# A change to a kernel

A Trainium2 kernel in raw Bass. Each change is traced through the code before it is run; then its result is given, and at the end why.

## The inputs

From the reference program:

~~~python
kernel_name = 'mk_flamingo_gated_d2_seqx_r8_6f0e6f'
~~~

The reference program's inputs, by name, type and shape:

~~~text
x: float32 [16, 128, 256]
ctx_2048: float32 [16, 128, 256]
mask_Bx1x2048_fk1: float32 [16, 1, 256]
g_xattn: float32 [2]
g_ffn: float32 [2]
L0_xattn_Wq: float32 [128, 128]
L0_xattn_bq: float32 [128]
L0_xattn_Wk: float32 [128, 128]
L0_xattn_bk: float32 [128]
L0_xattn_Wv: float32 [128, 128]
L0_xattn_bv: float32 [128]
L0_ffn_router_weight: float32 [8, 256]
L0_ffn_gate_up_proj: float32 [8, 352, 256]
L0_ffn_down_proj: float32 [8, 256, 176]
L0_ffn_sh_gate_w: float32 [704, 256]
L0_ffn_sh_up_w: float32 [704, 256]
L0_ffn_sh_down_w: float32 [256, 704]
L0_ffn_shared_gate_w: float32 [1, 256]
L1_xattn_Wq: float32 [256, 2048]
L1_xattn_Wk: float32 [256, 512]
L1_xattn_Wv: float32 [256, 512]
L1_xattn_Wo: float32 [2048, 256]
L1_xattn_q_norm_w: float32 [128]
L1_xattn_k_norm_w: float32 [128]
L1_ffn_w_gate: float32 [1024, 256]
L1_ffn_w_up: float32 [1024, 256]
L1_ffn_w_down: float32 [256, 1024]
~~~

## The kernel

This version passes the check below. Parts that the changes do not touch are left out, as marked.

~~~python
from contextlib import ExitStack
import numpy as np
import concourse.bass as bass
from concourse import mybir
F32 = mybir.dt.float32
F32R = mybir.dt.float32r
BF16 = mybir.dt.bfloat16
ALU = mybir.AluOpType
ACT = mybir.ActivationFunctionType
AX = mybir.AxisListType
B, S, D = 16, 128, 256
P = 128
# ... lines 13 to 20 left out
ROUND = 12582912.0
class Batch:
    def __init__(self, number, half, parity):
        self.number, self.half, self.parity = number, half, parity
    def plus(self, n):
        parity = self.parity + n
        return Batch(self.number + n, self.half + parity // 2, parity % 2)
def fixed(n):
    return Batch(n, n // 2, n % 2)
def wait(engine, semaphore, value):
    if isinstance(value, int) and value <= 0:
        return
    engine.wait_ge(semaphore, value)
def paired_loop(engine, first, last, step):
    with engine.Fori(first // 2, last // 2) as half:
        for parity in range(2):
            step(Batch(half * 2 + parity, half, parity))
def attention0(nc, ctx_mem, shared, x, ctx, mask, wq, wk, wv, bq, bk, bv, consts):
    xres, ident, gates = shared["x"], shared["ident"], shared["gates"]
    def sb(name, shape, dt=F32):
        return ctx_mem.enter_context(nc.sbuf_tensor(name, shape, dt))
# ... lines 42 to 57 left out
    xn = sb("a_xn", [P, D])
# ... lines 59 to 88 left out
    with nc.Block() as block:
        @block.sync
        def _(sp):
# ... lines 92 to 131 left out
            def step(b):
                load(b.plus(2))
                distribute(b.plus(1))
            for n in range(2):
                step(fixed(n))
            paired_loop(sp, 2, B - 2, step)
            distribute(fixed(B - 1))
        @block.tensor
        def _(pe):
            def project_qk(b):
# ... lines 142 to 145 left out
                nc.tensor.matmul(misc[:, 0:D], w_sb[:, 0, :], xn[:], start=True, stop=True)
# ... lines 147 to 211 left out
            def step(b, one=True, two=True):
                done = 0
                for tile, halves in zip(range(1, 7), (0, 3, 3, 3, 3, 4)):
                    turn = [halves // 3, halves // 3, halves - halves // 3 * 2] if one else [0] * 3
                    pass2(b, tile)
                    if two and tile == 1:
                        project_qk(b.plus(2))
                    if not one and tile == 5:
                        wait(pe, s["bit_sums"], 4)
                        nc.tensor.matmul(misc[:, 0:3], ones[:], bit_sum[:], start=True, stop=True).then_inc(s["bit_mean"], 1)
                    if one and tile == 2:
                        project_v(b.plus(1), int(two))
                    for part in range(3):
                        for _ in range(turn[part]):
                            pass1(b.plus(1), done)
                            done += 1
                        if part < 2:
                            weigh(b, tile - 1, part)
                pass2(b, 7)
                for k in range(2):
                    weigh(b, 6, k)
                    if one and k == 0:
                        transpose_max(b.plus(1), int(two))
                if one:
                    pass2(b.plus(1), 0)
                for k in range(2):
                    weigh(b, 7, k)
            for n in range(2):
                step(fixed(n))
            paired_loop(pe, 2, B - 2, step)
# ... lines 242 to 244 left out
        def _(dve):
# ... lines 246 to 264 left out
            def normalise(b):
                wait(dve, s["qk_psum"], b.number)
                nc.vector.tensor_scalar(xn[:], xres[:, b.number, :], mv[:, b.number, 0:1],
                                        rstd[:, bass.ds(b.number, 1)],
                                        ALU.subtract, ALU.mult).then_inc(s["xn_ready"], 1)
            def full_qk(b):
                wait(dve, s["qk_psum"], b.number + 1)
                wait(dve, s["split_done"], 2 * b.number)
                for i in range(2):
                    nc.vector.scalar_tensor_tensor(full[i][:], misc[:, i * D:(i + 1) * D], bias[:, i:i + 1],
                                                   maskb[:, b.number, :], ALU.add, ALU.mult).then_inc(s["full_done"], 1)
# ... lines 276 to 292 left out
            def value_bias(b):
                wait(dve, s["v_psum"], b.number + 1)
                wait(dve, s["vst_ready"], 4 * b.number)
                nc.vector.tensor_tensor(vt[:], misc[:, 0:D].rearrange("p (c n) -> p c n", c=2),
                                        bv_row[:].unsqueeze(1).broadcast_to([P, 2, P]), ALU.add).then_inc(s["vt_ready"], 1)
# ... lines 298 to 309 left out
            def finish(b):
# ... lines 311 to 316 left out
                nc.vector.tensor_tensor(xres[:, b.number, :], xres[:, b.number, :], tmp[:], ALU.add).then_inc(s["fin_done"], 1)
# ... lines 318 to 334 left out
            def step(b, one=True, two=True, before=True):
                def reduce(first, last):
                    if one:
                        for half in range(first, last):
                            reduce_max(b.plus(1), half)
                if two:
                    normalise(b.plus(2))
                if one:
                    stack_k(b.plus(1))
                if two:
                    full_qk(b.plus(2))
                    split_qk(b.plus(2))
                reduce(0, 3)
                if one:
                    value_bias(b.plus(1))
                reduce(3, 6)
                if before:
                    inverse(b.plus(-1))
                reduce(6, 9)
                if before:
                    finish(b.plus(-1))
                reduce(9, 16)
            step(fixed(0), before=False)
            step(fixed(1))
            paired_loop(dve, 2, B - 2, step)
# ... lines 360 to 363 left out
            for i in range(3):
                nc.vector.tensor_reduce(bit_sum[:, i:i + 1], bit_f[:, i, :], AX.X, ALU.add,
# ... lines 366 to 375 left out
            for i in range(3):
                dve.wait_ge(s["bit_chain"], i + 3)
                nc.vector.tensor_scalar(bit_f[:, i, :], bit_f[:, i, :], -1.0, ROUND,
                                        ALU.max, ALU.add).then_inc(s["bit_chain"], 1)
            for i in range(3):
                dve.wait_ge(s["bit_chain"], i + 6)
                nc.vector.tensor_scalar(shared["bit_w"][i][:], bit_f[:, i, :], ROUND, None, ALU.subtract)
# ... lines 383 to 385 left out
        def _(act):
# ... lines 387 to 395 left out
            def shift(b):
                wait(act, s["mt_ready"], b.number + 1)
                nc.scalar.activation(qst[b.parity][96:96 + HEADS0, :, :],
                                     misc[0:HEADS0, 0:D].unsqueeze(1).broadcast_to([HEADS0, GROUPS, D]),
# ... lines 400 to 421 left out
            def step(b, one=True, before=True):
                for tile in range(8):
                    exps(b, tile)
                    if before and tile == 0:
                        evacuate(b.plus(-1))
                    if one and tile == 0:
                        stack_q(b.plus(1))
                if one:
                    shift(b.plus(1))
            step(fixed(0), before=False)
            step(fixed(1))
            paired_loop(act, 2, B - 2, step)
# ... lines 434 to 437 left out
        def _(pool):
            def settle():
                pool.nop(nofuse=True)
            def mask_rows(b):
# ... lines 442 to 445 left out
                settle()
                for g in range(GROUPS):
                    nc.gpsimd.tensor_scalar(krep[96:128, g, :], mrow[b.parity][96:128, :],
                                            cst[96:128, C_KA:C_KA + 1], cst[96:128, C_KB + g:C_KB + g + 1],
                                            ALU.mult, ALU.add).then_inc(s["q3_krep"], 1)
                wait(pool, s["q_stacked"], b.number)
                wait(pool, s["q3_krep"], 4 * (b.number + 1))
                settle()
                nc.gpsimd.tensor_scalar(qrep[96:128, :, :],
                                        mrow[b.parity][96:128, :].unsqueeze(1).broadcast_to([32, GROUPS, D]),
                                        cst[96:128, C_QA:C_QA + 1], cst[96:128, C_QB:C_QB + 1],
                                        ALU.mult, ALU.add).then_inc(s["q3_qrep"], 1)
            def stack_k(b):
# ... lines 459 to 461 left out
                settle()
# ... lines 463 to 465 left out
            def place_v(b):
# ... lines 467 to 470 left out
                settle()
                for c in range(2):
                    for half in range(2):
                        first = vst[b.parity][:, c, 8 * half:8 * half + 8, :]
                        flat = first.rearrange("p h n -> p (h n)")
                        out = bass.AP(flat.tensor, flat.offset + 64 * half, [list(flat.ap[0]), [P + 8, 8], [1, 8]])
# ... lines 477 to 496 left out
            def step(b):
                stack_k(b.plus(1))
                place_v(b.plus(1))
                mask_rows(b.plus(2))
            for n in range(2):
                step(fixed(n))
            paired_loop(pool, 2, B - 2, step)
            stack_k(fixed(B - 1))
            place_v(fixed(B - 1))
TILES, GROUPS_OF_TILES = 4, 4
TOK = TILES * S
EXPERTS = 8
# ... lines 509 to 511 left out
def mixture(nc, mem, shared, weights, router, select, rank):
    xres, ident, gates, stats = shared["x"], shared["ident"], shared["gates"], shared["stats"]
    def sb(name, shape, dt=F32):
        return mem.enter_context(nc.sbuf_tensor("m_" + name, shape, dt))
# ... lines 516 to 527 left out
    xn = sb("xn", [P, TILES, D])
# ... lines 529 to 550 left out
    names = """in0 stage0 stage1 stage2 stage3 eps_done aggr sqrt_done rstd_done sel_done hi_w lo_w
# ... lines 552 to 556 left out
    with nc.Block() as block:
# ... lines 558 to 566 left out
        def _(pe):
            def transpose_x(n, kc):
# ... lines 569 to 574 left out
                for t in range(TILES):
                    last = nc.tensor.transpose(misc[:, t * S:(t + 1) * S], xn[:, t, kc * P:(kc + 1) * P], ident[:])
# ... lines 577 to 583 left out
            def transpose_logits(n):
                wait(pe, s["logit_read"], n + 1)
                pe.nop(nofuse=True)
# ... lines 587 to 676 left out
        def _(dve):
            def normalise(n):
                wait(dve, s["tr_ready"], 2 * n)
                for t in range(TILES):
                    b = TILES * n + t
                    nc.vector.tensor_scalar(xn[:, t, :], xres[:, b, :], mv[:, b, 0:1], rstd[:, bass.ds(b, 1)],
# ... lines 683 to 693 left out
            def route_a(n):
# ... lines 695 to 698 left out
                chain(nc.vector.tensor_tensor(e[:, :, 0:EXPERTS], logits[:, :, 0:EXPERTS],
                                              r1[:].unsqueeze(2).broadcast_to([P, TILES, EXPERTS]), ALU.subtract), base + 2)
                chain(nc.vector.tensor_scalar(e[:, :, EXPERTS:], logits[:, :, EXPERTS:EXPERTS + 1], -1.0, None, ALU.mult), base + 3)
            def pick(base, src, w):
                wide = [P, TILES, EXPERTS]
                chain(nc.vector.tensor_reduce(r1[:], src, AX.X, ALU.max), base + 1)
                chain(nc.vector.tensor_tensor(w[:], src, r1[:].unsqueeze(2).broadcast_to(wide), ALU.is_equal), base + 2)
                chain(nc.vector.tensor_tensor(w[:], w[:], rank_sb[:], ALU.mult), base + 3)
                chain(nc.vector.tensor_reduce(r1[:], w[:], AX.X, ALU.max), base + 4)
                chain(nc.vector.tensor_tensor(w[:], w[:], r1[:].unsqueeze(2).broadcast_to(wide), ALU.is_equal), base + 5)
            def route_b(n):
# ... lines 710 to 714 left out
                ins = nc.vector.scalar_tensor_tensor(w2[:], w1[:], -4.0, probs, ALU.mult, ALU.add)
                chain(ins, base + 9)
                wide = [P, TILES, EXPERTS]
                chain(nc.vector.tensor_reduce(r1[:], w2[:], AX.X, ALU.max), base + 10)
                chain(nc.vector.tensor_tensor(w2[:], w2[:], r1[:].unsqueeze(2).broadcast_to(wide), ALU.is_equal), base + 11)
                chain(nc.vector.tensor_tensor(w2[:], w2[:], rank_sb[:], ALU.mult), base + 12)
                chain(nc.vector.tensor_reduce(r1[:], w2[:], AX.X, ALU.max), base + 13)
                chain(nc.vector.tensor_tensor(w2[:], w2[:], r1[:].unsqueeze(2).broadcast_to(wide), ALU.is_equal), base + 14)
                chain(nc.vector.tensor_tensor(w1[:], w1[:], w2[:], ALU.add), base + 15)
# ... lines 724 to 727 left out
            def route_c(n):
                base = COMB * n
                wide = [P, TILES, EXPERTS]
                probs = e[:, :, 0:EXPERTS]
                chain2(nc.vector.tensor_tensor(w1[:], w1[:], probs, ALU.mult), base + 1)
                chain2(nc.vector.tensor_reduce(r1[:], w1[:], AX.X, ALU.add), base + 2)
                chain2(nc.vector.reciprocal(r1[:], r1[:]), base + 3)
                chain2(nc.vector.tensor_tensor(comb_f[:, :, 0:EXPERTS], w1[:],
                                               r1[:].unsqueeze(2).broadcast_to(wide), ALU.mult), base + 4)
                chain2(nc.vector.tensor_scalar(e[:, :, EXPERTS:], e[:, :, EXPERTS:], 1.0, None, ALU.add), base + 5)
# ... lines 738 to 761 left out
            def add_y(n, half):
                wait(dve, s["y_ready"], 2 * n + half + 1)
                tiles = xres[:, bass.ds(TILES * n + 2 * half, 2), :].rearrange("p t d -> p (t d)")
                nc.vector.scalar_tensor_tensor(tiles, misc[:], gates[:, 2:3], tiles, ALU.mult,
                                               ALU.add).then_inc(s["y_read"], 1)
# ... lines 767 to 795 left out
            last.then_inc(s["aggr"], 1)
            dve.wait_ge(s["in0"], 48)
            nc.vector.tensor_copy(select_r[:], select_f[:]).then_inc(s["sel_done"], 1)
            dve.wait_ge(s["sqrt_done"], 1)
# ... lines 800 to 816 left out
        def _(act):
# ... lines 818 to 870 left out
            act.wait_ge(s["aggr"], 1)
            act.wait_ge(s["eps_done"], 1)
            nc.scalar.activation(rstd[:], mv[:, :, 1], ACT.Sqrt, bias=eps[:, 0:1]).then_inc(s["sqrt_done"], 1)
# ... lines 874 to 886 left out
KV, HPK = 4, 4
# ... lines 888 to 890 left out
def attention1(nc, mem, shared, weights, norm_w, ctx):
    xres, ident, gates, stats = shared["x"], shared["ident"], shared["gates"], shared["stats"]
    def sb(name, shape, dt=F32):
        return mem.enter_context(nc.sbuf_tensor("c_" + name, shape, dt))
# ... lines 895 to 904 left out
    half_neg = sb("half_neg", [P, KV])
    cbuf = [sb(f"ctx{i}", [P, D]) for i in range(2)]
    xn = sb("xn", [P, D])
# ... lines 908 to 912 left out
    rms = sb("rms", [P, 5 * KV])
# ... lines 914 to 930 left out
    names = """in0 stage0 stage1 hi_w lo_w eps_done aggr sqrt_done rstd_done wqk_done ctx_in0 ctx_in1 xn_done
        x_tr x_hi x_lo pj_ready sq_done ssq_done ms_done rms_done mul_done v_read kt_tr kt_read qt_tr qt_read
# ... lines 933 to 937 left out
    def spread(ap):
        return ap.unsqueeze(2).broadcast_to([P, 4, 128])
    with nc.Block() as block:
        @block.sync
        def _(sp):
            def step(b):
                wait(sp, s["x_tr"], b.number - 1)
                sp.dma_start(cbuf[b.parity][:], ctx[b.number]).then_inc(s[f"ctx_in{b.parity}"], 16)
# ... lines 946 to 952 left out
            paired_loop(sp, 2, B, step)
        @block.tensor
        def _(pe):
            def transpose_in(b):
# ... lines 957 to 960 left out
                for src, at in ((xn, 0), (cbuf[b.parity], 2)):
# ... lines 962 to 965 left out
            def project(a, c):
# ... lines 967 to 974 left out
                for kc in range(2):
                    row = kc + (2 if c < 2 else 0)
# ... lines 977 to 981 left out
                    nc.tensor.matmul(pj[c % 2][:], in_hi[:, row, :], wh, start=kc == 0, stop=False)
                    nc.tensor.matmul(pj[c % 2][:], in_hi[:, row, :], wl, start=False, stop=False)
                    last = nc.tensor.matmul(pj[c % 2][:], in_lo[:, row, :], wh, start=False, stop=kc == 1)
# ... lines 985 to 1096 left out
            paired_loop(pe, 2, B - 2, step)
# ... lines 1098 to 1100 left out
        def _(dve):
            def normalise(b):
                wait(dve, s["x_tr"], b.number)
                nc.vector.tensor_scalar(xn[:], xres[:, b.number, :], mv[:, b.number, 0:1], rstd[:, bass.ds(b.number, 1)],
# ... lines 1105 to 1110 left out
            def sum_squares(a, k):
                wait(dve, s["sq_done"], 5 * a.number + k + 1)
                nc.vector.tensor_reduce(ssq[:, 4 * k:4 * k + 4], heads(sq[k % 2][:]),
                                        AX.X, ALU.add).then_inc(s["ssq_done"], 1)
            def scale(a, k):
                wait(dve, s["rms_done"], 5 * a.number + k + 1)
# ... lines 1117 to 1123 left out
                nc.vector.tensor_tensor(heads(dst[:]), heads(pj[bank][:]), spread(rms[:, 4 * k:4 * k + 4]),
# ... lines 1125 to 1137 left out
            def total(b, i):
                wait(dve, s["exp_done"], 4 * b.number + i + 1)
                nc.vector.tensor_reduce(tot[:, 4 * i:4 * i + 4], heads(probs[i][:]), AX.X, ALU.add).then_inc(s["sum_done"], 1)
# ... lines 1141 to 1146 left out
            def add_out(b):
                wait(dve, s["out_ready"], 4 * b.number + 4)
                nc.vector.scalar_tensor_tensor(xres[:, b.number, :], out[:, 0:D], gates[:, 1:2], xres[:, b.number, :],
                                               ALU.mult, ALU.add).then_inc(s["x_done"], 1)
                wait(dve, s["x_done"], b.number + 1)
                nc.vector.bn_stats(stats[:, b.number, :], xres[:, b.number, :])
            def step(b, do_b=True, do_a=True, do_x=True):
                a = b.plus(1)
                if do_a:
                    sum_squares(a, 0)
                if do_b:
                    shift(b, 0)
                if do_a:
                    scale(a, 0)
                if do_b:
                    total(b, 0)
                    shift(b, 1)
                if do_a:
                    evacuate_k(a)
                    sum_squares(a, 1)
                if do_b:
                    total(b, 1)
                    shift(b, 2)
                if do_a:
                    scale(a, 1)
                    sum_squares(a, 2)
                if do_b:
                    total(b, 2)
                    split_out(b, 0)
                if do_a:
                    scale(a, 2)
                    sum_squares(a, 3)
                if do_b:
                    shift(b, 3)
                    split_out(b, 1)
                    total(b, 3)
                if do_a:
                    scale(a, 3)
                    sum_squares(a, 4)
                if do_b:
                    split_out(b, 2)
                if do_x:
                    normalise(b.plus(2))
                if do_a:
                    scale(a, 4)
                if do_x:
                    split_in(b.plus(2))
                if do_b:
                    split_out(b, 3)
                    add_out(b)
            nc.vector.memset(eps[:], LN_EPS).then_inc(s["eps_done"], 1)
            nc.vector.memset(half_neg[:], -0.5).then_inc(s["eps_done"], 1)
            for b in range(B):
                last = nc.vector.bn_aggr(mv[:, b, :], stats[:, b, :])
            last.then_inc(s["aggr"], 1)
# ... lines 1202 to 1204 left out
            dve.wait_ge(s["sqrt_done"], 1)
# ... lines 1206 to 1216 left out
            paired_loop(dve, 2, B - 2, step)
# ... lines 1218 to 1220 left out
        def _(act):
# ... lines 1222 to 1251 left out
            def step(b, do_b=True, do_a=True, do_x=True):
                a = b.plus(1)
                if do_a:
                    square(a, 0)
                if do_b:
                    exp(b, 0)
                if do_a:
                    values(a)
                if do_b:
                    exp(b, 1)
                if do_a:
                    square(a, 1)
                if do_b:
                    evacuate_p(b, 0)
                if do_a:
                    square(a, 2)
                if do_b:
                    exp(b, 2)
                    evacuate_p(b, 1)
                    split_out(b, 0)
                if do_a:
                    evacuate_q(a, 0)
                    square(a, 3)
                if do_b:
                    exp(b, 3)
                    split_out(b, 1)
                    evacuate_p(b, 2)
                if do_a:
                    evacuate_q(a, 1)
                    square(a, 4)
                if do_b:
                    split_out(b, 2)
                    evacuate_p(b, 3)
                if do_a:
                    evacuate_q(a, 2)
                if do_x:
                    split_in(b.plus(2))
                if do_b:
                    split_out(b, 3)
                if do_a:
                    evacuate_q(a, 3)
            act.wait_ge(s["aggr"], 1)
            act.wait_ge(s["eps_done"], 1)
            nc.scalar.activation(rstd[:], mv[:, :, 1], ACT.Sqrt, bias=eps[:, 0:1]).then_inc(s["sqrt_done"], 1)
            step(fixed(-2), do_b=False, do_a=False)
            for j in range(PIECES):
                wait(act, s[f"stage{j % 2}"], 16 * (j // 2 + 1))
                copy(w_hi[:, j, :], stage[j % 2][:]).then_inc(s["hi_w"], 1)
            step(fixed(-1), do_b=False)
            for n in range(2):
                step(fixed(n))
            paired_loop(act, 2, B - 2, step)
            step(fixed(B - 2), do_x=False)
            step(fixed(B - 1), do_a=False, do_x=False)
        @block.gpsimd
        def _(pool):
            def settle():
                pool.nop(nofuse=True)
            def root(a, k):
                n = 5 * a.number + k
                cols = slice(4 * k, 4 * k + 4)
                wait(pool, s["ssq_done"], n + 1)
                settle()
                nc.gpsimd.tensor_scalar(ms[:, cols], ssq[:, cols], 1.0 / HD1, RMS_EPS, ALU.mult, ALU.add).then_inc(s["ms_done"], 1)
                wait(pool, s["ms_done"], n + 1)
                settle()
                nc.gpsimd.tensor_tensor(rms[:, cols], ms[:, cols], half_neg[:], ALU.pow).then_inc(s["rms_done"], 1)
            def norm(b, i):
                wait(pool, s["inv_done"], 4 * b.number + i + 1)
                settle()
                nc.gpsimd.tensor_tensor(heads(probs[i][:]), heads(probs[i][:]), spread(inv[:, 4 * i:4 * i + 4]),
                                        ALU.mult).then_inc(s["norm_done"], 1)
            def step(b, do_b=True, do_a=True):
                for i in range(4):
                    if do_a:
                        root(b.plus(1), i)
                    if do_b:
                        norm(b, i)
                if do_a:
                    root(b.plus(1), 4)
            pool.wait_ge(s["eps_done"], 2)
            step(fixed(-1), do_b=False)
            for n in range(2):
                step(fixed(n))
            paired_loop(pool, 2, B - 2, step)
            step(fixed(B - 2))
            step(fixed(B - 1), do_a=False)
HCH = FF // P
def bitlinear(nc, mem, shared, out):
    xres, gates, stats = shared["x"], shared["gates"], shared["stats"]
    ident_f = shared["ident"]
    def sb(name, shape, dt=F32):
        return mem.enter_context(nc.sbuf_tensor("d_" + name, shape, dt))
    def ps(name, cols, dt=F32):
        return mem.enter_context(nc.psum_tensor("d_" + name, [P, cols], dt))
    wq = shared["bit_w"]
    wmean = shared["bit_mean"]
# ... lines 1349 to 1354 stand in the diff
    xn = sb("xn", [P, B, D])
    amax = sb("amax", [P, B])
    qs = sb("qs", [P, B])
    unit = sb("unit", [P, B])
    gate_a = sb("gate_a", [P, B])
    up_a = sb("up_a", [P, B])
    down_a = sb("down_a", [P, B])
    xq = sb("xq", [P, B, D], BF16)
    xq_t = [sb(f"xq_t{i}", [P, 2, P], BF16) for i in range(2)]
    sg = [sb(f"sg{i}", [P, FF]) for i in range(2)]
    h = [sb(f"h{i}", [P, FF]) for i in range(2)]
    hs = sb("hs", [P, FF])
    sq = sb("sq", [P, FF])
    ssq = sb("ssq", [P, 2])
    hms = sb("hms", [P, 2])
    hr = sb("hr", [P, 2])
    hmax = sb("hmax", [P, B])
    hunit = sb("hunit", [P, B])
    hqs = sb("hqs", [P, B])
    hq = [sb(f"hq{i}", [P, FF], BF16) for i in range(2)]
    hq_t = [sb(f"hq_t{i}", [P, FF], BF16) for i in range(2)]
    g_ps = ps("g", FF)
    u_ps = ps("u", FF)
# ... lines 1378 to 1384 stand in the diff
    with nc.Block() as block:
        @block.sync
        def _(sp):
            def store(b):
                wait(sp, s["x_done"], b.number + 1)
                sp.dma_start(out[b.number], xres[:, b.number, :]).then_inc(s["stored"], 16)
            for n in range(2):
                store(fixed(n))
            paired_loop(sp, 2, B, store)
            sp.wait_ge(s["stored"], 16 * B)
# ... lines 1395 to 1400 stand in the diff
                last.then_inc(s["xt_ready"], 1)
            def gate_up(b):
                wait(pe, s["xt_read"], b.number + 1)
                for i, (bank, free, ready) in enumerate(((g_ps, "silu_done", "g_ready"), (u_ps, "h_done", "u_ready"))):
                    wait(pe, s[free], b.number)
                    for half in range(2):
                        for kc in range(2):
                            last = nc.tensor.matmul(bank[:, half * 512:(half + 1) * 512], xq_t[b.parity][:, kc, :],
                                                    wq[i][:, kc * FF + half * 512:kc * FF + (half + 1) * 512],
                                                    start=kc == 0, stop=kc == 1)
                    last.then_inc(s[ready], 1)
            def transpose_h(b):
                wait(pe, s["hq_done"], b.number + 1)
                wait(pe, s["ht_read"], b.number)
                for c in range(HCH):
                    last = nc.tensor.transpose(h_tr[:, c * P:(c + 1) * P], hq[b.parity][:, c * P:(c + 1) * P], ident[:])
                last.then_inc(s["ht_ready"], 1)
            def down(b):
                wait(pe, s["ht_read"], b.number + 1)
                wait(pe, s["x_done"], b.number)
                for c in range(HCH):
                    last = nc.tensor.matmul(y_ps[:, 0:D], hq_t[b.parity][:, c * P:(c + 1) * P], wq[2][:, c * D:(c + 1) * D],
                                            start=c == 0, stop=c == HCH - 1)
                last.then_inc(s["y_ready"], 1)
            def step(b, one=True, two=True, behind=2):
                if one:
                    gate_up(b.plus(1))
                if two:
                    transpose_x(b.plus(2))
                if behind > 1:
# ... lines 1431 to 1438 stand in the diff
            for n in range(2):
                step(fixed(n), behind=n)
            paired_loop(pe, 2, B - 2, step)
            step(fixed(B - 2), two=False)
            step(fixed(B - 1), one=False, two=False)
            down(fixed(B - 2))
            transpose_h(fixed(B - 1))
            down(fixed(B - 1))
        @block.vector
        def _(dve):
# ... lines 1449 to 1454 stand in the diff
            last.then_inc(s["aggr"], 1)
            dve.wait_ge(s["sqrt_done"], 1)
            nc.vector.reciprocal(rstd[:], rstd[:]).then_inc(s["x_chain"], 1)
            dve.wait_ge(s["x_chain"], 1)
            for b in range(B):
                last = nc.vector.tensor_scalar(xn[:, b, :], xres[:, b, :], mv[:, b, 0:1], rstd[:, b:b + 1],
                                               ALU.subtract, ALU.mult)
            nc.vector.tensor_tensor(rms[:], rstd[:], rstd[:], ALU.mult).then_inc(s["x_chain"], 1)
            dve.wait_ge(s["x_chain"], 2)
            nc.vector.tensor_tensor(rms[:], rms[:], mv[:, :, 1], ALU.mult).then_inc(s["x_chain"], 1)
            dve.wait_ge(s["x_chain"], 3)
            nc.vector.tensor_scalar(rms[:], rms[:], RMS_EPS, None, ALU.add).then_inc(s["x_chain"], 1)
            nc.vector.tensor_reduce(amax[:], xn[:], AX.X, ALU.max, apply_absolute_value=True).then_inc(s["x_chain"], 1)
            dve.wait_ge(s["rms_done"], 1)
            dve.wait_ge(s["x_chain"], 5)
            nc.vector.tensor_tensor(amax[:], amax[:], rms[:], ALU.mult).then_inc(s["x_chain"], 1)
            dve.wait_ge(s["x_chain"], 6)
# ... lines 1472 to 1477 stand in the diff
            def product(b):
                wait(dve, s["silu_done"], b.number + 1)
                wait(dve, s["u_ready"], b.number + 1)
                wait(dve, s["sq_done"], b.number - 1)
                nc.vector.scalar_tensor_tensor(h[b.parity][:], u_ps[:], col(up_a, b), sg[b.parity][:],
                                               ALU.mult, ALU.mult).then_inc(s["h_done"], 1)
            def largest(b):
                wait(dve, s["h_done"], b.number + 1)
                nc.vector.tensor_reduce(col(hmax, b), h[b.parity][:], AX.X, ALU.max,
                                        apply_absolute_value=True).then_inc(s["max_done"], 1)
            def scales(b):
                n = b.number
                wait(dve, s["pow_done"], n + 1)
                wait(dve, s["max_done"], n + 1)
                nc.vector.tensor_scalar(col(hmax, b), col(hmax, b), hr[:, b.parity:b.parity + 1], Q_EPS, ALU.mult, ALU.max).then_inc(s["h_chain"], 1)
                wait(dve, s["h_chain"], 4 * n + 1)
                nc.vector.tensor_scalar(col(hunit, b), col(hmax, b), 1.0 / 127, None, ALU.mult).then_inc(s["h_chain"], 1)
                wait(dve, s["h_chain"], 4 * n + 2)
                nc.vector.reciprocal(col(hqs, b), col(hunit, b)).then_inc(s["h_chain"], 1)
                nc.vector.tensor_scalar(col(down_a, b), col(hunit, b), wmean[:, 2:3], gates[:, 3:4],
                                        ALU.mult, ALU.mult).then_inc(s["h_chain"], 1)
            def quantise(b):
                wait(dve, s["h_chain"], 4 * b.number + 4)
                wait(dve, s["hq_done"], b.number)
                nc.vector.tensor_scalar(hs[:], h[b.parity][:], hr[:, b.parity:b.parity + 1], col(hqs, b),
                                        ALU.mult, ALU.mult).then_inc(s["hs_done"], 1)
                wait(dve, s["hs_done"], b.number + 1)
                wait(dve, s["ht_ready"], b.number - 1)
                nc.vector.tensor_scalar(hq[b.parity][:], hs[:], ROUND, ROUND, ALU.add, ALU.subtract).then_inc(s["hq_done"], 1)
            def add_y(b):
                wait(dve, s["y_ready"], b.number + 1)
                nc.vector.scalar_tensor_tensor(xres[:, b.number, :], y_ps[:, 0:D], col(down_a, b), xres[:, b.number, :],
                                               ALU.mult, ALU.add).then_inc(s["x_done"], 1)
            def step(b, one=True, behind=2):
                if one:
                    product(b.plus(1))
                scales(b)
                quantise(b)
                if one:
                    largest(b.plus(1))
                if behind > 1:
                    add_y(b.plus(-2))
            product(fixed(0))
            largest(fixed(0))
            for n in range(2):
                step(fixed(n), behind=n)
            paired_loop(dve, 2, B - 2, step)
            step(fixed(B - 2))
            step(fixed(B - 1), one=False)
            for n in range(B - 2, B):
                add_y(fixed(n))
        @block.scalar
        def _(act):
            def evacuate_x(b):
                wait(act, s["xt_ready"], b.number + 1)
                wait(act, s["u_ready"], b.number - 1)
                nc.scalar.activation(xq_t[b.parity][:].rearrange("p a n -> p (a n)"), x_tr[:],
                                     ACT.Copy).then_inc(s["xt_read"], 1)
            def silu(b):
                wait(act, s["g_ready"], b.number + 1)
                wait(act, s["h_done"], b.number - 1)
                nc.scalar.activation(sg[b.parity][:], g_ps[:], ACT.Silu,
                                     scale=gate_a[:, bass.ds(b.number, 1)]).then_inc(s["silu_done"], 1)
            def square(b):
                wait(act, s["h_done"], b.number + 1)
                wait(act, s["sq_done"], b.number)
                nc.scalar.activation(sq[:], h[b.parity][:], ACT.Square,
                                     accum_out=ssq[:, b.parity:b.parity + 1]).then_inc(s["sq_done"], 1)
            def evacuate_h(b):
                wait(act, s["ht_ready"], b.number + 1)
                wait(act, s["y_ready"], b.number - 1)
                nc.scalar.activation(hq_t[b.parity][:], h_tr[:], ACT.Copy).then_inc(s["ht_read"], 1)
            act.wait_ge(s["aggr"], 1)
            act.wait_ge(s["set_done"], 1)
            nc.scalar.activation(rstd[:], mv[:, :, 1], ACT.Sqrt, bias=eps[:, 0:1]).then_inc(s["sqrt_done"], 1)
            evacuate_x(fixed(0))
            act.wait_ge(s["w_chain"], 1)
            silu(fixed(0))
            evacuate_x(fixed(1))
            square(fixed(0))
            def step(b, one=True, two=True, behind=2):
                if one:
                    silu(b.plus(1))
                if two:
                    evacuate_x(b.plus(2))
                if behind > 0:
                    evacuate_h(b.plus(-1))
                if one:
                    square(b.plus(1))
            for n in range(2):
                step(fixed(n), behind=n)
            paired_loop(act, 2, B - 2, step)
            step(fixed(B - 2), two=False)
            step(fixed(B - 1), one=False, two=False)
# ... lines 1572 to 1599 stand in the diff
        def sb(name, shape):
            return kept.enter_context(nc.sbuf_tensor(name, shape, F32))
        shared = {"x": sb("x", [S, B, D]),
                  "stats": sb("stats", [S, B, 6]),
                  "ident": sb("ident", [P, P]), "gates": sb("gates", [P, 4]), "ident_dram": ident,
                  "gates_dram": gates, "mask_col_dram": mask_col, "bit_dram": bit_w, "semaphores": kept,
                  "bit_mean": sb("bit_mean", [P, 3]),
                  "bit_w": [kept.enter_context(nc.sbuf_tensor(f"bit_w{i}", [P, 2 * FF], BF16)) for i in range(3)]}
        with ExitStack() as mem:
            attention0(nc, mem, shared, x, ctx, mask, wq0, wk0, wv0, bq0, bk0, bv0, consts)
        with ExitStack() as mem:
            mixture(nc, mem, shared, mix_w, router, select, rank)
        with ExitStack() as mem:
            attention1(nc, mem, shared, att_w, norm_w, ctx)
        with ExitStack() as mem:
            bitlinear(nc, mem, shared, out)
def attention0_consts():
    c = np.zeros((P, CONST_COLS), np.float32)
    for head in range(GH):
        for quadrant in range(3):
            c[32 * quadrant + HD0 * head:32 * quadrant + HD0 * (head + 1), head] = 1
        c[96 + head:96 + HEADS0:GH, head] = 1
        c[112:116, head] = 1
    c[112:114, 4], c[112:116, 5] = -1, 1
    c[114, 6], c[115, 6] = NEG_HI, NEG_LO
    for group in range(GROUPS):
        c[96 + GH * group:96 + GH * (group + 1), 7 + group] = 1
        c[[112, 114], 7 + group], c[[113, 115], 7 + group] = -NEG_HI, -NEG_LO
    return c
def expert_rows(expert, shared_expert):
    rows = np.zeros((CHUNKS * P, D), np.float32)
    n = expert.shape[0] * expert.shape[1]
    rows[:n] = expert.reshape(n, D)
    rows[n:n + shared_expert.shape[0]] = shared_expert
    return rows
def pack_mixture(gate_up, down, sh_gate, sh_up, sh_down):
    inner = gate_up.shape[1] // 2
    parts = []
    for expert, one in ((gate_up[:, :inner], sh_gate), (gate_up[:, inner:], sh_up)):
        rows = expert_rows(expert, one)
        parts.append(rows.reshape(CHUNKS, P, 2, P).transpose(0, 3, 2, 1).reshape(CHUNKS, P, D))
    parts.append(expert_rows(down.transpose(0, 2, 1), sh_down.T).reshape(CHUNKS, P, D))
    return np.concatenate(parts, axis=2)
def select_matrix(inner, shared_inner):
    owner = np.concatenate([np.repeat(np.arange(EXPERTS), inner), np.full(shared_inner, EXPERTS)])
    select = np.zeros((SEL_ROWS, CHUNKS * P), np.float32)
    rows = np.arange(owner.size)
    select[owner, rows] = 1
    select[SEL_ROWS // 2 + owner, rows] = 1
    return select
def pack_attention1(wk, wv, wq, wo):
    halves = slice(0, P), slice(P, D)
    pieces = [np.concatenate([wk[h], wv[h]], axis=1) for h in halves]
    pieces += [wq[h][:, c * 1024:(c + 1) * 1024] for h in halves for c in range(2)]
    pieces += list(wo.reshape(KV, HPK, HD1, D).transpose(0, 2, 1, 3).reshape(KV, HD1, HPK * D))
    return np.stack(pieces)
def pack_bitlinear(*weights):
    return np.stack([w.T.reshape(w.shape[1] // P, P, w.shape[0]).transpose(1, 0, 2).reshape(P, -1) for w in weights])
def kernel(**inputs):
    import concourse.bacc as bacc
    from concourse.bass_utils import run_bass_kernel_spmd
    a = {name: np.asarray(value) for name, value in inputs.items()}
    mask = a["mask_Bx1x2048_fk1"]
    l0 = {n: a["L0_ffn_" + n] for n in ("gate_up_proj", "down_proj", "sh_gate_w", "sh_up_w", "sh_down_w")}
    router = np.concatenate([a["L0_ffn_router_weight"], a["L0_ffn_shared_gate_w"]])
    layout = {
        "x": a["x"], "ctx": a["ctx_2048"], "mask": mask,
        "mask_col": mask.reshape(B, 2, P).transpose(2, 0, 1),
        "gates": np.concatenate([a["g_xattn"], a["g_ffn"]]).reshape(1, 4),
        "wq0": a["L0_xattn_Wq"].T, "wk0": a["L0_xattn_Wk"].T, "wv0": a["L0_xattn_Wv"].T,
        "bq0": a["L0_xattn_bq"].reshape(P, 1), "bk0": a["L0_xattn_bk"].reshape(P, 1),
        "bv0": a["L0_xattn_bv"].reshape(1, P),
        "consts": attention0_consts(), "ident": np.eye(P, dtype=np.float32),
        "mix_w": pack_mixture(*l0.values()),
        "router": router.T.reshape(2, P, EXPERTS + 1).transpose(1, 0, 2),
        "select": select_matrix(l0["gate_up_proj"].shape[1] // 2, l0["sh_gate_w"].shape[0]),
        "rank": np.tile(np.arange(EXPERTS, 0, -1, dtype=np.float32), (P, TILES, 1)),
        "att_w": pack_attention1(*(a["L1_xattn_" + n] for n in ("Wk", "Wv", "Wq", "Wo"))),
        "norm_w": np.stack([a["L1_xattn_q_norm_w"], a["L1_xattn_k_norm_w"]], axis=1),
        "bit_w": pack_bitlinear(*(a["L1_ffn_" + n] for n in ("w_gate", "w_up", "w_down"))),
# ... lines 1680 to 1691 left out
~~~

## The check

Each version is built for the chip and then run in the instruction-level simulator with its race detector on. The run must end, and the outputs must be finite and agree with the reference within bounds. A version can fail by a data race, a semaphore race, a deadlock, NaN or inf, wrong values, a read of memory that it has not written, or a refusal by the build. The simulator fills memory that was never written with NaN and refuses most reads of bytes that still belong to an earlier tile. The race detector takes semaphore waits and drains, with what follows from them, as order. Queue order serves between TensorE's matmuls and transposes, except in the row-tile case below; on another engine it does not order a compute instruction's write after an earlier compute instruction's read, whatever the distance. It also counts as data races, when nothing orders them, two engines on one PSUM bank and 32-partition quadrant, reads included; two matmuls from different row tiles of one tiling mode into one bank and quadrant; and two Pool instructions in which different Q7 cores both read or both write the same 16 partitions, the cores being counted from each operand's start partition. A wait on an engine's compute instruction covers its earlier compute instructions. Most reads of SBUF or PSUM bytes last written under another tensor's name are refused, padding included.

## Change 1, to the kernel above

~~~diff
--- before.py
+++ after.py
@@ -1349,6 +1349,7 @@
     ident = sb("ident", [P, P], BF16)
     eps = sb("eps", [P, 1])
     half_neg = sb("half_neg", [P, B])
+    magic = sb("magic", [P, 1])
     mv = sb("mv", [P, B, 2])
     rstd = sb("rstd", [P, B])
     rms = sb("rms", [P, B])
@@ -1378,7 +1379,7 @@
     h_tr = ps("h_tr", FF, BF16)
     x_tr = ps("x_tr", 2 * P, BF16)
     y_ps = ps("y", 512)
-    names = """set_done aggr sqrt_done x_chain rms_done xq_done w_chain xt_ready xt_read
+    names = """set_done aggr sqrt_done x_chain rms_done xq_done xq_steps rq_done w_chain xt_ready xt_read
         g_ready u_ready silu_done h_done sq_done max_done ms_done pow_done h_chain hs_done hq_done
         ht_ready ht_read y_ready x_done stored""".split()
     s = {n: shared["semaphores"].enter_context(nc.semaphore("d_" + n)) for n in names}
@@ -1395,6 +1396,7 @@
         @block.tensor
         def _(pe):
             def transpose_x(b):
+                wait(pe, s["xq_done"], b.number + 1)
                 wait(pe, s["xt_read"], b.number)
                 for kc in range(2):
                     last = nc.tensor.transpose(x_tr[:, kc * P:(kc + 1) * P], xq[:, b.number, kc * P:(kc + 1) * P], ident[:])
@@ -1431,8 +1433,7 @@
                     down(b.plus(-2))
                 if behind > 0:
                     transpose_h(b.plus(-1))
-            pe.wait_ge(s["set_done"], 3)
-            pe.wait_ge(s["xq_done"], B)
+            pe.wait_ge(s["set_done"], 4)
             transpose_x(fixed(0))
             gate_up(fixed(0))
             transpose_x(fixed(1))
@@ -1449,6 +1450,7 @@
             col = lambda t, b: t[:, bass.ds(b.number, 1)]
             nc.vector.memset(eps[:], LN_EPS).then_inc(s["set_done"], 1)
             nc.vector.memset(half_neg[:], -0.5).then_inc(s["set_done"], 1)
+            nc.vector.memset(magic[:, 0:1], ROUND).then_inc(s["set_done"], 1)
             nc.vector.tensor_copy(ident[:], ident_f[:]).then_inc(s["set_done"], 1)
             for b in range(B):
                 last = nc.vector.bn_aggr(mv[:, b, :], stats[:, b, :])
@@ -1472,6 +1474,7 @@
             nc.vector.tensor_scalar(unit[:], amax[:], Q_EPS, 1.0 / 127, ALU.max, ALU.mult).then_inc(s["x_chain"], 1)
             dve.wait_ge(s["x_chain"], 7)
             nc.vector.reciprocal(qs[:], unit[:]).then_inc(s["x_chain"], 1)
+            nc.vector.tensor_tensor(amax[:], rms[:], qs[:], ALU.mult).then_inc(s["rq_done"], 1)
             nc.vector.tensor_scalar(gate_a[:], unit[:], wmean[:, 0:1], None, ALU.mult).then_inc(s["w_chain"], 1)
             nc.vector.tensor_scalar(up_a[:], unit[:], wmean[:, 1:2], None, ALU.mult).then_inc(s["w_chain"], 1)
             dve.wait_ge(s["w_chain"], 2)
@@ -1572,28 +1575,42 @@
             evacuate_h(fixed(B - 1))
         @block.gpsimd
         def _(pool):
-            pool.wait_ge(s["set_done"], 2)
-            pool.wait_ge(s["x_chain"], 4)
-            nc.gpsimd.tensor_tensor(rms[:], rms[:], half_neg[:], ALU.pow).then_inc(s["rms_done"], 1)
-            pool.wait_ge(s["x_chain"], 8)
-            for b in range(B):
-                nc.gpsimd.tensor_scalar(xn[:, b, :], xn[:, b, :], rms[:, b:b + 1], qs[:, b:b + 1], ALU.mult,
-                                        ALU.mult).then_inc(s["rms_done"], 1)
-            for b in range(B):
-                pool.wait_ge(s["rms_done"], b + 2)
-                nc.gpsimd.tensor_scalar(xq[:, b, :], xn[:, b, :], ROUND, ROUND, ALU.add,
+            wide = [P, D]
+            def settle():
+                pool.nop(nofuse=True)
+            def round_x(b):
+                row = xn[:, b.number, :]
+                settle()
+                nc.gpsimd.tensor_tensor(row, row, amax[:, bass.ds(b.number, 1)].broadcast_to(wide),
+                                        ALU.mult).then_inc(s["xq_steps"], 1)
+                wait(pool, s["xq_steps"], 2 * b.number + 1)
+                settle()
+                nc.gpsimd.tensor_tensor(row, row, magic[:].broadcast_to(wide), ALU.add).then_inc(s["xq_steps"], 1)
+                wait(pool, s["xq_steps"], 2 * b.number + 2)
+                settle()
+                nc.gpsimd.tensor_tensor(xq[:, b.number, :], row, magic[:].broadcast_to(wide),
                                         ALU.subtract).then_inc(s["xq_done"], 1)
             def inverse_root(b):
                 wait(pool, s["sq_done"], b.number + 1)
-                pool.nop(nofuse=True)
+                settle()
                 at = slice(b.parity, b.parity + 1)
                 nc.gpsimd.tensor_scalar(hms[:, at], ssq[:, at], 1.0 / FF, RMS_EPS, ALU.mult, ALU.add).then_inc(s["ms_done"], 1)
                 wait(pool, s["ms_done"], b.number + 1)
-                pool.nop(nofuse=True)
+                settle()
                 nc.gpsimd.tensor_tensor(hr[:, at], hms[:, at], half_neg[:, 0:1], ALU.pow).then_inc(s["pow_done"], 1)
-            for n in range(2):
+            def step(b):
+                inverse_root(b)
+                round_x(b.plus(AHEAD))
+            AHEAD = 4
+            pool.wait_ge(s["set_done"], 4)
+            pool.wait_ge(s["x_chain"], 4)
+            nc.gpsimd.tensor_tensor(rms[:], rms[:], half_neg[:], ALU.pow).then_inc(s["rms_done"], 1)
+            pool.wait_ge(s["rq_done"], 1)
+            for n in range(AHEAD):
+                round_x(fixed(n))
+            paired_loop(pool, 0, B - AHEAD, step)
+            for n in range(B - AHEAD, B):
                 inverse_root(fixed(n))
-            paired_loop(pool, 2, B, inverse_root)
 def program(nc, x, ctx, mask, mask_col, gates, wq0, wk0, wv0, bq0, bk0, bv0, consts, ident,
             mix_w, router, select, rank, att_w, norm_w, bit_w, out):
     with ExitStack() as kept:
~~~

### Trace

1. The diff, hunk by hunk.
   - `magic`, a new SBUF tensor `[P, 1]` F32.
   - Semaphores `xq_steps` and `rq_done` are added to `names`.
   - TensorE: `transpose_x` gains `wait(pe, s["xq_done"], b.number + 1)`.
   - TensorE prologue: the `set_done` wait goes from 3 to 4, and the wait `xq_done >= B` goes away.
   - VectorE: a memset of `magic` with a `set_done` increment, placed third of four.
   - VectorE: a new `tensor_tensor(amax, rms, qs, mult)` incrementing `rq_done`, directly after the reciprocal that writes `qs`.
   - Pool: the bulk loops over 16 rows are replaced by `round_x`, three ops per row on `xn` and `xq`. Four rows are done ahead and the rest are interleaved with `inverse_root`. The wait on `x_chain >= 8` is dropped and a wait on `rq_done >= 1` is added.

2. `magic` and `set_done`. VectorE now issues four increments: `eps`, `half_neg`, `magic`, `ident`. TensorE and Pool both wait for 4, which is the full count. ScalarE waits for 1, which the `eps` memset, first on the queue, supplies as before. `magic[:, 0:1]` is the whole tensor, so Pool never reads unwritten bytes of it. The cost is 4 payload bytes per partition plus any padding. Closed by `pool.wait_ge(s["set_done"], 4)`.

3. `x_chain` recounted in the printed VectorE code: 1 is the `rstd` reciprocal, 2 `rstd*rstd`, 3 `rms*var`, 4 the `RMS_EPS` add, 5 the `amax` reduce, 6 `amax*rms`, 7 `unit`, 8 `reciprocal(qs[:], unit[:])`. The last wait on this semaphore before the reciprocal is `dve.wait_ge(s["x_chain"], 7)`. The line after the reciprocal is the new `nc.vector.tensor_tensor(amax[:], rms[:], qs[:], ALU.mult)`. The hunk is contiguous, so no hidden line stands between the two.

4. Operands of that new op, taken one at a time.
   - `rms`: last written by Pool's `pow`, which increments `rms_done`. VectorE waited for `rms_done >= 1` before `amax*rms`, so this read is ordered.
   - `amax` as destination: its last reader is the `unit` op, which is increment 7, and VectorE waited for 7. The write after that read is ordered.
   - `qs`: written by the reciprocal, increment 8. Does anything on VectorE wait for 8 before the read? The printed lines give `wait 7`, reciprocal, `tensor_tensor`, so nothing does.

5. Does VectorE queue order cover this read after write? The Trainium skill's VectorE page says the pipeline drain after an op is a start-to-start gap and not a data-visibility fence. It reports stale same-engine reads measured with no semaphore between two consecutive ops, and names a semaphore or an intervening op as a cure. Here the two ops are adjacent. Both touch the whole `[128, 16]` of `qs`, so they overlap completely. The check takes waits and drains as order, and there is no explicit drain instruction. The surrounding code handles this same pattern with waits, for instance `wait(dve, s["h_chain"], 4 * n + 2)` before `reciprocal(col(hqs, b), col(hunit, b))`, which reads `hunit`. The suspicion does not close: the write of `qs` and its read are unordered.

6. Could an order come from elsewhere? Before the change, the reader of `qs` was Pool, behind `pool.wait_ge(s["x_chain"], 8)`. That wait is deleted, and the read of `qs` has moved to VectorE. Pool's new `rq_done` wait comes after the reading op and cannot order that op's own read. Nothing else printed waits for `x_chain` 8. The next VectorE wait, `w_chain >= 2`, stands after the new op. The race is present on every schedule.

7. Pool prologue and `round_x`, row 0. `rq_done >= 1` is an increment of a later VectorE instruction than the `xn` writes, the reduce that reads `xn`, and the `unit` op. So Pool may overwrite `xn` and read `amax`. For row 0 the multiply makes `xq_steps` 1, and the wait is `2*0 + 1`. The add makes it 2, and the wait is 2. The subtract writes `xq` and makes `xq_done` 1. For row 1 the waits are 3 and 4. For row 15 they are 31 and 32. All increments come from Pool in sequence, and each is waited on before the next step. Rows are disjoint, so the subtract of row b and the multiply of row b+1 share only read operands: `magic` is read by one and `amax` by the other. All operands start at partition 0, so each core meets its own partitions. All operands are SBUF, and `[P, 1]` broadcast to `[P, 256]` is a step-0 source. These steps close.

8. Loop trips. `paired_loop(pool, 0, 12, step)` runs b = 0 to 11, with `inverse_root(b)` then `round_x(b + 4)`. `plus(4)` on parity 0 gives half + 2, parity 0. On parity 1 the sum is 5, which gives half + 2, parity 1. At b = 11 row 15 is rounded. The tail runs `inverse_root` for 12 to 15. Every row is rounded once and every root is taken once. `AHEAD` is assigned before the first call of `step`, so its late definition is harmless.

9. Could the interleaving hang? `inverse_root(0)` needs `sq_done >= 1`, hence `h_done` 1, hence `gate_up(0)` and `transpose_x(0)`, which need only `xq_done >= 1`. Rows 0 to 3 are done by then. In the middle, at b = 6, Pool waits for `sq_done` 7, which rests on `gate_up(6)`. TensorE reaches it after `transpose_x(7)` at most, which needs `xq_done` 8. By then Pool has completed rows 0 to 9, the last with b = 5. At b = 15, all 16 rows are done. No cycle appears.

10. TensorE's removed bulk wait. `transpose_x(b)` reads only row b of `xq`, now behind `xq_done >= b + 1`. The last row, b = 15, waits for 16, and the total of increments is 16. `xq` is never rewritten. Closed.

11. Values. The row was formed as `(xn * rms) * qs`, then rounded in one two-op instruction. It now is `xn * (rms * qs)` with the rounded sum stored as fp32 between add and subtract. A rare tie may move by one quantum, which is a small effect. The constant 12582912.0 is exact in fp32. `unit` and `gate_a` are untouched. No later printed line reads `amax` for its old meaning.

12. Weighing. The loop counts, the deadlock question, operand legality and first writers all close. One fault stands and is certain: `qs` is written by the reciprocal and read by the very next VectorE op, while the last `x_chain` wait before it covers only 7 of 8. The forecast is that the race detector reports this read after write on `qs`, early in the last layer and ahead of any comparison of values.

Verdict before the run: it fails with a data race (chance of passing: 4 in 100).

### Result

The version failed with a data race.

~~~text
RaceCondition: Single-core race (core 0)
READ(d_qs) without proper synchronization with prior op WRITE(d_qs) which is DVE instruction #1586, but this READ is only synchronized with DVE instructions through #1585.
Prior Instruction I-8692 : DVE Reciprocal wait:S[d_x_chain]>=7 out=[dt.float32@d_qs_set:[[16, 128], [1, 16]]] in=[dt.float32@d_unit_set:[[16, 128], [1, 16]]]  update:S[d_x_chain]++1
Current Instruction I-8693 : DVE TensorTensor out=[dt.float32@d_amax_set:[[16, 128], [1, 16]]] in=[dt.float32@d_rms_set:[[16, 128], [1, 16]], dt.float32@d_qs_set:[[16, 128], [1, 16]]] op=AluOpType.mult  update:S[d_rq_done]++1
~~~

## Trying a fix

Step 4 found this fault. Reciprocal I-8692, DVE instruction #1586, writes `qs` after waiting only for `d_x_chain` 7. TensorTensor I-8693 reads it, synchronized only through #1585. The new `amax` line needs a VectorE wait for 8 in front of it.

~~~diff
--- before.py
+++ after.py
@@ -1475,4 +1475,5 @@
             dve.wait_ge(s["x_chain"], 7)
             nc.vector.reciprocal(qs[:], unit[:]).then_inc(s["x_chain"], 1)
+            dve.wait_ge(s["x_chain"], 8)
             nc.vector.tensor_tensor(amax[:], rms[:], qs[:], ALU.mult).then_inc(s["rq_done"], 1)
             nc.vector.tensor_scalar(gate_a[:], unit[:], wmean[:, 0:1], None, ALU.mult).then_inc(s["w_chain"], 1)
~~~

The reciprocal supplies the eighth and last increment of `x_chain`, so the wait can be met and orders the read of `qs`. No count or memory size changes. Pool's multiply stays behind `rq_done`, and its three steps per row are chained. What remains is a race in the interleaved rows that the first message hid, or rounding ties moved by `xn * (rms * qs)`; both look unlikely. Chance of passing: 92 in 100.

The patched version passed the check.

The pass confirms that the read of `qs` is now ordered and that no second fault lay behind it in the simulator; the patched version was not run on a chip. The wait cures the fault and keeps the whole change. The multiply, and the `gate_a` and `up_a` ops queued behind it, now follow the reciprocal's completion. The printed code shows another place to mend, which was not tried: the multiply could stand behind `dve.wait_ge(s["w_chain"], 2)`, because a wait on the `up_a` op also covers the reciprocal before it.

## Why change 1 failed

The deciding rule is that of the Trainium skill's VectorE page: queue order on VectorE does not make a read after a write safe. Before the change `pool.wait_ge(s["x_chain"], 8)` ordered Pool's read of `qs`. That page reports stale same-engine reads measured on trn2 for back-to-back ops without a semaphore, so a chip may be exposed too; this exact pair was not run on one.

The trace in hindsight. The forecast was right, and steps 3 to 6 decided it.

Step 9 says of `gate_up(6)` "after `transpose_x(7)` at most, which needs `xq_done` 8". That holds as an upper bound but is not TensorE's order. TensorE's step n issues `gate_up(n+1)` before `transpose_x(n+2)`, so `gate_up(6)` is in step 5, and the last `transpose_x` ahead of it is `transpose_x(6)` from step 4, needing `xq_done` 7. The count of 8 still holds for `sq_done` 7, by a path that the step leaves out: ScalarE's step 5 issues `evacuate_x(7)` before `square(6)`, and that needs `transpose_x(7)`, hence `xq_done` 8.

In the same way `square(fixed(0))` stands after `evacuate_x(fixed(1))`, so `sq_done` 1 needs `xq_done` 2, and the step's `xq_done >= 1` is not the whole requirement. The conclusion stands, since Pool has rounded rows 0 to 3 before `inverse_root(0)` and rows 0 to 9 before `inverse_root(6)`.

Step 7 says that the subtract of row b and the multiply of row b+1 "share only read operands". They share none: one reads `magic` and the other `amax`, as the step itself goes on to say.

The pass with only the wait added settles, for the simulator, the doubts on deadlock, values and the Pool operands. Steps 4 and 5 rest on printed lines, with no guess at left-out ones.

To carry over. When a new VectorE op reads what an earlier VectorE op writes, check that a drain, or a wait that covers the writer, stands between them; the wait may be on the writer's own increment or on that of a later VectorE compute instruction. A wait that another engine held for its read does not carry over.
